# A change to a kernel

A Trainium2 kernel in raw Bass. Each change is traced through the code before it is run; then its result is given, and at the end why.

## The inputs

From the reference program:

~~~python
kernel_name = 'mk_xattn_ffn_d4_seqx_r8_f13c59'
~~~

The reference program's inputs, by name, type and shape:

~~~text
x: float32 [8, 256, 128]
ctx_1024: float32 [8, 256, 128]
mask_BxS2_ik0: int32 [8, 256]
mask_BxS2_bk0: bool [8, 256]
L0_xattn_W_Q: float32 [16, 128, 8]
L0_xattn_W_K: float32 [16, 128, 8]
L0_xattn_W_V: float32 [16, 128, 8]
L0_xattn_g_w: float32 [128, 128]
L0_xattn_g_b: float32 [128]
L0_xattn_out_w: float32 [128, 128]
L0_xattn_out_b: float32 [128]
L0_ffn_router_w: float32 [8, 128]
L0_ffn_router_b: float32 [8]
L0_ffn_w1: float32 [8, 512, 128]
L0_ffn_b1: float32 [8, 512]
L0_ffn_w2: float32 [8, 128, 512]
L0_ffn_b2: float32 [8, 128]
L1_xattn_w_cq: float32 [128]
L1_xattn_b_cq: float32 []
L1_xattn_w_c: float32 [128]
L1_xattn_b_c: float32 []
L1_xattn_w_q: float32 [128]
L1_xattn_b_q: float32 []
L1_xattn_W_l: float32 [128, 512]
L1_xattn_b_l: float32 [128]
L1_ffn_Wr: float32 [128, 8]
L1_ffn_Wu: float32 [7, 128, 512]
L1_ffn_Wg: float32 [7, 128, 512]
L1_ffn_Wd: float32 [7, 512, 128]
L1_ffn_Wu_s: float32 [128, 512]
L1_ffn_Wg_s: float32 [128, 512]
L1_ffn_Wd_s: float32 [512, 128]
L2_xattn_Wq: float32 [128, 128]
L2_xattn_bq: float32 [128]
L2_xattn_Wk: float32 [128, 128]
L2_xattn_bk: float32 [128]
L2_xattn_Wv: float32 [128, 128]
L2_xattn_bv: float32 [128]
L2_xattn_Wo: float32 [128, 128]
L2_xattn_bo: float32 [128]
L2_ffn_w1: float32 [512, 128]
L2_ffn_conv_w: float32 [512, 1, 3]
L2_ffn_conv_b: float32 [512]
L2_ffn_w2: float32 [128, 512]
L3_xattn_ln_x_w: float32 [128]
L3_xattn_ln_x_b: float32 [128]
L3_xattn_ln_l_w: float32 [128]
L3_xattn_ln_l_b: float32 [128]
L3_xattn_Wq: float32 [128, 512]
L3_xattn_Wkv: float32 [128, 1024]
L3_xattn_q_scale: float32 [64]
L3_xattn_k_scale: float32 [64]
L3_xattn_Wo: float32 [512, 128]
L3_xattn_ln_o_w: float32 [128]
L3_xattn_ln_o_b: float32 [128]
L3_ffn_router_w0: float32 [128, 32]
L3_ffn_wg0: float32 [32, 128, 64]
L3_ffn_wu0: float32 [32, 128, 64]
L3_ffn_wd0: float32 [32, 64, 128]
L3_ffn_router_w1: float32 [128, 32]
L3_ffn_wg1: float32 [32, 128, 64]
L3_ffn_wu1: float32 [32, 128, 64]
L3_ffn_wd1: float32 [32, 64, 128]
~~~

## The kernel

This version passes the check below. Parts that the changes do not touch are left out, as marked.

~~~python
from contextlib import ExitStack
import numpy as np
import concourse.bass as bass
from concourse import mybir
F32, BF16, I32, U32, U8 = mybir.dt.float32, mybir.dt.bfloat16, mybir.dt.int32, mybir.dt.uint32, mybir.dt.uint8
R32 = mybir.dt.float32r
ALU = mybir.AluOpType
ACT = mybir.ActivationFunctionType
AX = mybir.AxisListType
P = 128
B, S, D = 8, 256, 128
TILES = B * S // P
# ... lines 13 to 16 left out
ROUND = 1.5 * 2.0 ** 23
# ... lines 18 to 62 left out
L0x.1*2 L0f.0 L0x.2 L0x.3*4 L0f.0*4 L0x.3 L0f.0*3 L0x.2*3 L0x.3*3 L0x.2*2 L0x.3*5 L0f.1 L0f.0*16 L0f.1*4
L0f.0*7 L0f.1*3 L0f.0*15 L1x.0 L0f.1*11 L1x.1 L0f.1 L1x.0*2 L1x.1*2 L0f.1 L1x.0 L0f.1 L0f.0*2 L0f.1 L1x.0
L1x.1 L1x.2 L0f.1 L1x.1 L0f.1 L1x.0*2 L1x.3 L0f.1 L1x.0 L1x.1*2 L0f.1 L1x.1 L1x.2*2 L0f.1 L1x.2 L1x.3*2 L1x.2
L0f.1 L1x.3 L0f.1*2 L1x.3 L0f.1*2 L1x.2*2 L0f.1*2 L1x.3*2 L0f.1 L1x.2 L1x.3 L1f.0 L0f.1*4 L1f.0*7 L0f.1*6
L1x.4 L1f.0*2 L1x.4*2 L1x.5 L1x.4 L1f.0 L1x.5*2 L0f.1*2 L1x.5 L1f.0*2 L1x.4 L1f.0 L1x.6 L1x.5 L1f.0 L1x.4*2
L1f.0 L1x.7 L1f.0*2 L1x.4 L1f.0*2 L1x.6*2 L1f.0 L1x.5*2 L1f.0*2 L1x.6 L1x.5 L1f.0*2 L1x.6 L1f.0 L1x.7*2 L1f.0
L1x.7*2 L1x.6*3 L1x.7*2 L1f.0*4 L2x.0 L1x.7 L2x.1 L1f.1 L2x.0*6 L1f.1*4 L2x.0 L1f.1 L2x.0 L1f.1 L2x.0*3
L1f.1*2 L2x.1*3 L1f.0*2 L1f.1*2 L2x.1*2 L2x.2 L1f.1 L2x.0*7 L1f.1 L2x.1 L1f.1 L2x.0*4 L2x.1*5 L1f.1*2 L2x.2*3
L1f.1*4 L2x.2*2 L2x.1*7 L1f.1 L2x.2 L2x.3 L1f.1*2 L2x.2 L2x.1*4 L1f.1 L2x.2 L1f.1*3 L2x.3*3 L2x.2*3 L2x.3*4
L1f.1*4 L2x.3 L1f.1*2 L2x.3*3 L2x.2*7 L2f.0 L2x.4 L2f.1 L2x.2*4 L2x.3*7 L2f.0*2 L2x.5 L2x.4*3 L2x.3*4 L2f.1*2
# ... lines 73 to 86 left out
L3f.3*2 L3f.2*8 L3f.3*6 L0x.0 L0x.1 L0x.2 L0x.3 L0f.0 L0f.1 L1x.0 L1x.1 L1x.2 L1x.3 L1x.4 L1x.5 L1x.6 L1x.7
# ... lines 88 to 91 left out
L0x.0*5 L0x.1*4 L0x.0*5 L0x.1 L0x.2 L0x.0 L0x.2*3 L0x.0*2 L0x.2 L0x.1*6 L0x.3 L0x.1*2 L0x.3*3 L0f.0*4 L0x.3
L0f.0*4 L0x.2*8 L0x.3*8 L0f.0*12 L0f.1*4 L0f.0*5 L0f.1*4 L0f.0*14 L0f.1*11 L1x.0*3 L0f.1*2 L1x.1*3 L0f.1 L1x.0
L0f.1 L1x.0*2 L1x.1 L0f.1 L1x.0 L0f.1 L1x.1*3 L0f.1 L1x.2*3 L0f.1*2 L1x.3*3 L1x.2 L0f.1*2 L1x.3 L0f.1*2
L1x.2*2 L1x.3*2 L1x.2 L0f.1*2 L1x.3 L0f.1*5 L1f.0*10 L1x.4*3 L1f.0 L1x.5*3 L1x.4 L1f.0*2 L1x.5 L1f.0 L1x.4*2
L1f.0 L1x.4 L1f.0*3 L1x.6*3 L1x.5*2 L1f.0*2 L1x.7*3 L1f.0 L1x.5 L1f.0*2 L1x.6 L1f.0*5 L1x.6*2 L1x.7 L1x.6
L1x.7*3 L2x.0*3 L1f.1*4 L2x.1 L1f.1*2 L2x.1*2 L1f.1*3 L2x.0*14 L1f.1*3 L2x.0 L1f.1 L2x.0*3 L1f.1 L2x.2 L1f.1*2
L2x.2*2 L2x.1*14 L1f.1 L2x.1 L1f.1*5 L2x.1*3 L1f.1*2 L2x.3 L1f.1 L2x.3*2 L1f.1*3 L2x.2*15 L2x.3*14 L2x.2*3
# ... lines 99 to 111 left out
L3f.3*4 L3f.2 L3f.3 L3f.2*5 L3f.3*15 L3f.2 L3f.3*11 L0x.0*2 L0x.1*2 L0x.2*2 L0x.3*2 L0f.0*10 L0f.1*10 L1x.0*2
L1x.1*2 L1x.2*2 L1x.3*2 L1f.0*5 L1x.4*2 L1x.5*2 L1x.6*2 L1x.7*2 L2x.0*3 L1f.1*5 L2x.1*3 L2x.2*3 L2x.3*3
# ... lines 114 to 117 left out
L0x.0 L0x.1 L0x.2 L1x.0 L0x.3 L0f.0*9 L0f.1*9 L0f.0*35 L0f.1*35 L1f.0*8 +L2x L1f.0*22 L2x.0*5 L2x.1 L1f.1*8
L2x.1*4 L2x.2*5 L2x.3*5 L1f.1*22 L2f.0 L2f.1 L2x.4*5 L2x.5*5 L2f.2 L2x.6 L3x.0 L2x.6*4 L2f.3 L2f.4 L2x.7
L3x.0*11 L2x.7*4 L3x.1 L2f.5 L3x.2 L3x.1*11 L2f.6 L2f.7 L3x.3 L3x.2*11 L3x.4 L3x.3*11 L3f.0*9 L3x.5 L3f.0
L3x.4*11 L3f.0*18 L3x.6 L3f.1*9 L3x.5*11 L3f.1 L3f.0*7 L3f.1*18 L3x.7 L3x.6*11 L3f.1*7 L3x.7*11 L3f.2*10
L3f.3*10 L3f.2*25 L3f.3*25 L0x.0*14 L0x.1*14 L0x.2*14 L1x.0*8 L0x.3*14 L0f.0*5 L0f.1*5 L1f.0*3 L2x.0*19
L2x.1*19 L1f.1*3 L2x.2*19 L2x.3*19 L2f.0*17 L2f.1*17 L2x.4*19 L2x.5*19 L2f.2*17 L2x.6*19 L3x.0*27 L2f.3*17
# ... lines 124 to 127 left out
+L2f +L0f +L1x L0f.0*36 L0f.1*9 L0f.0 +L1f L0f.0*4 L0f.1*24 L3x.0 L0f.1*8 L1f.0*9 +L2x L1f.0*20 L1f.1*29 L3x.1
L2f.0 +L3x L3x.2 L3x.3 +L3f L3f.0 L3x.4 L3f.0*20 L3x.5 L3x.6 L3f.0*10 L3f.1*21 L3f.0 L3f.1*2 L3x.7 L3f.1*9
L3f.2*29 L3f.3*9 L3f.2 L3f.3*11 L3f.2*2 L3f.3*12 L0f.0*8 L0f.1*8 L3x.0*38 L1f.0*4 L3x.1*38 L1f.1*4 L2f.0*17
# ... lines 131 to 135 left out
        self.eng, self.sem, self.n, self.waited, self.told = eng, sem, 0, {}, None
    def wait_ge(self, sem, n):
        if n > self.waited.get(sem.name, 0):
            self.waited[sem.name] = n
            self.eng.wait_ge(sem, n)
    def step(self):
        self.n += 1
        self.told = (self.sem, self.n)
        return self.sem, 1
    def tell(self, sem, n):
        self.told = (sem, n)
        return sem, 1
    def settle(self):
        if self.told:
            self.wait_ge(*self.told)
class Arena:
    def __init__(self, ap, words, split_view):
        self.slab, self.split_view, self.words, self.at = ap, split_view, words, 0
    def cut(self, shape, dt=F32):
        n = int(np.prod(shape[1:]))
        words = n if dt in (F32, I32, R32) else (n + 1) // 2 if dt == BF16 else (n + 3) // 4
        words += words % 2
        v = (self.split_view if dt == R32 else self.slab)[0:shape[0], self.at:self.at + words]
# ... lines 159 to 163 left out
        if len(shape) == 3:
            v = v.rearrange("p (a b) -> p a b", a=shape[1])
        if len(shape) == 4:
            v = v.rearrange("p (a b c) -> p a b c", a=shape[1], b=shape[2])
# ... lines 168 to 195 left out
        self.index, self.ap, self.before, self.read = index, ap, before, None
# ... lines 197 to 212 left out
def build(nc, ins, out):
    ctx = ExitStack()
    with ctx:
        sems = {}
        def sem(name):
            if name not in sems:
                sems[name] = ctx.enter_context(nc.semaphore(name))
            return sems[name]
        def sb(name, shape, dt=F32):
            t = ctx.enter_context(nc.sbuf_tensor(name, shape, dt))
            return t[tuple(slice(None) for _ in shape)]
        T, V, A, G, Y = nc.tensor, nc.vector, nc.scalar, nc.gpsimd, nc.sync
        pe, dve, act, pool = (Lane(e, sem(n)) for e, n in (
            (T, "pe_step"), (V, "dve_step"), (A, "act_step"), (G, "pool_step")))
        sync = Lane(Y, None)
# ... lines 228 to 251 left out
        zeros, onesb, before = keep([P, P]), keep([P, P], BF16), keep([P, P], BF16)
        order8, blocks8 = keep([P, 8]), keep([1, 32])
        early = {}
        after_route, after_l2f = slab["G"].at, {}
        routed_rows, routed_made = {}, {}
        for name, blocks, used in (("L0f", 23, 23), ("L1f", 15, 14), ("L3f", 24, 24)):
            for u in (0, 1) if name != "L3f" else ((0, 0), (0, 1), (1, 0), (1, 1)):
                tag = str(u) if name != "L3f" else f"{u[0]}_{u[1]}"
                routed_rows[name, u] = nc.dram_tensor(f"{name}_rows" + tag, (blocks * P, D), F32, kind="Internal").ap()
                routed_made[name, u] = nc.dram_tensor(f"{name}_made" + tag, (used * P, D), F32, kind="Internal").ap()
        x_v = ins["x"].rearrange("b (u p) d -> p (b u) d", p=P)
        c_v = ins["ctx_1024"].rearrange("b (u p) d -> p (b u) d", p=P)
        out_v = out.rearrange("b (u p) d -> p (b u) d", p=P)
        UNITS = {"L0x": 4, "L0f": 2, "L1x": 8, "L1f": 2, "L2x": 8, "L2f": 8, "L3x": 8, "L3f": 4}
        PARTS = {n: 2 if n in ("L0f", "L1f") else 1 for n in LAYERS}
        def loaded(name, n):
            return sem("in_" + name), 16 * n
        def load(name, dst, src):
            Y.dma_start(dst, src).then_inc(sem("in_" + name), 16)
# ... lines 271 to 276 left out
        def x_ready(name, tiles):
            k = LAYERS.index(name)
            if k == 0:
                return loaded(f"x{(tiles - 1) // GT}", 1)
            before = LAYERS[k - 1]
            if before in ROUTED:
                return sem(before + "_added"), (tiles * UNITS[before] * PARTS[before] - 1) // TILES + 1
            return done(before, (tiles * UNITS[before] - 1) // TILES)
        def tile_cols(t):
            return slice(t * P, (t + 1) * P)
        def pick_row(k):
            return identb[:, k:k + 1].to_broadcast([P, P])
        def rsq(cols):
            return rsq_v[:, cols], rsq_y[:, cols], rsq_t[:, cols]
        def rsqrt(lane, v, y, t, root=None, tells=None):
            eng = lane.eng
            lane.settle()
            eng.tensor_scalar(y.bitcast(I32), v.bitcast(I32), -0.5, float(0x5F3759DF), ALU.mult, ALU.add).then_inc(
# ... lines 295 to 331 left out
        def moments(name, u, tiles, tells):
# ... lines 333 to 338 left out
            for j, t in enumerate(tiles):
                V.bn_stats(stats[:, j, :], t).then_inc(*dve.step())
            dve.settle()
            for j in range(len(tiles)):
                V.bn_aggr(moment[k % 2][:, j, :], stats[:, j, :]).then_inc(
                    *(dve.tell(sem("moments"), k + 1) if j == len(tiles) - 1 else dve.step()))
# ... lines 345 to 358 left out
        def scaled_by_pool(name, u, tiles, dsts, tells, twice=()):
            k, n = ln_order[name, u], len(tiles)
# ... lines 361 to 363 left out
            for j in range(n):
                G.tensor_scalar(dsts[j], tiles[j], m[:, j, 0:1], rsq_y[:, first + j:first + j + 1], ALU.subtract,
# ... lines 366 to 405 left out
        def three_parts(rows, part, out, tells):
            pool.settle()
            G.tensor_copy(part[0], rows).then_inc(*pool.step())
            pool.settle()
            G.tensor_tensor(rows, rows, part[0], ALU.subtract).then_inc(*pool.step())
            pool.settle()
            G.tensor_copy(part[1], rows).then_inc(*pool.step())
            pool.settle()
            G.tensor_tensor(rows, rows, part[1], ALU.subtract).then_inc(*pool.step())
# ... lines 415 to 418 left out
            G.tensor_scalar(rows, rows, ident[:, 2:3], None, ALU.mult).then_inc(*pool.step())
            pool.settle()
            G.tensor_tensor(out, part[0], rows, ALU.add).then_inc(*pool.tell(*tells))
        def retention():
            H, HD, R = 16, 8, 4
            cut, cute, cutc, cutw = slab["B"].cut, slab["E"].cut, slab["C"].cut, slab["W"].cut
            w = cut([P, 7, P])
            rows = cut([P, 2, P])
# ... lines 427 to 450 left out
            wide = lambda a: a.unsqueeze(2).to_broadcast([P, GT * H, HD])
# ... lines 452 to 465 left out
            def on_pe(g):
# ... lines 467 to 527 left out
                for i in range(R):
                    bs = [banks.take(N, g, "s", i, r) for r in range(R)]
                    pe.wait_ge(sem("l0x_masked"), R * g + i + 1)
                    for t in range(GT):
                        for r in range(R):
                            if t == 0:
                                pe.wait_ge(*bs[r].clear)
# ... lines 535 to 537 left out
                            if t == GT - 1:
                                m.then_inc(bs[r].full[0])
# ... lines 540 to 548 left out
                T.matmul(b.ap.rearrange("p (t d) -> p t d", t=GT), onesb, rows_of_ret[:, 0:1, :].to_broadcast([P, GT, P]),
# ... lines 550 to 554 left out
                b = banks.take(N, g, "rows")
# ... lines 556 to 572 left out
                T.matmul(b.ap.rearrange("p (t d) -> p t d", t=GT), onesb, rows_of_ret[:, 1:2, :].to_broadcast([P, GT, P]),
# ... lines 574 to 579 left out
            def centre_values():
# ... lines 581 to 584 left out
                V.scalar_tensor_tensor(wv, means.unsqueeze(2).to_broadcast([P, H, HD]), -1.0 / HD, wv, ALU.mult,
                                       ALU.add).then_inc(*dve.tell(sem("constants"), 3))
            def on_dve(g):
                z = sets[g % 2]
                def rotated(key, dst, t0, tells):
                    dve.settle()
                    dve.wait_ge(*tab_in)
                    for j in range(2):
                        b = banks(N, g, key, j)
                        dve.wait_ge(*b.full)
                        V.tensor_tensor(rot[:, j, :].rearrange("p (b s) -> p b s", b=2),
                                        b.ap.rearrange("p (b s) -> p b s", b=2),
                                        tab[:, t0 + j:t0 + j + 1, :].to_broadcast([P, 2, S]),
# ... lines 598 to 613 left out
                V.tensor_tensor(z["state"], b.ap[:, 0:2 * P].rearrange("p (t d) -> p t d", t=2),
                                blockdiag.unsqueeze(1).to_broadcast([P, 2, P]), ALU.mult).then_inc(*dve.tell(*b.read))
                yield
                for i in range(R):
                    for r in range(R):
# ... lines 619 to 621 left out
                        V.tensor_tensor(by_tile(probs[(4 * i + r) % 8]), by_tile(b.ap), causal.unsqueeze(1).to_broadcast([P, GT, P]),
# ... lines 623 to 635 left out
                b = banks(N, g, "rows")
# ... lines 637 to 644 left out
            def on_act(g):
# ... lines 646 to 651 left out
                act.wait_ge(sem("zeroed"), g % 2 + 2)
# ... lines 653 to 680 left out
                b = banks(N, g, "rows")
# ... lines 682 to 690 left out
            def on_pool(g):
                norm_pool(N, g, GT)
                if g == 0:
                    for k, z in enumerate(sets):
                        G.memset(z["VMall"], 0.0).then_inc(*pool.tell(sem("zeroed"), k + 2))
                    pool.wait_ge(*win)
                    pool.wait_ge(*loaded("const", 1))
                    three_parts(rows, parts, rows_of_ret, (sem("l0x_rows"), 1))
# ... lines 699 to 710 left out
        def moe_gelu():
            E, F, K, NB = 8, 512, 2, 23
            FB = F // P
            N = "L0f"
            TU = 2 * GT
# ... lines 716 to 721 left out
            rowsb = cut([P, NB, P])
# ... lines 723 to 728 left out
            sent, made_rows = [routed_rows[N, u] for u in range(2)], [routed_made[N, u] for u in range(2)]
# ... lines 730 to 732 left out
            def on_sync(u):
                def weights(b):
                    n = u * NB + b
                    if n >= 4:
                        sync.wait_ge(*banks(N, (n - 4) // NB, "y", (n - 4) % NB).read)
                    Y.dma_start(ring[n % 4], ins["e0_w"][bass.ds(experts[b], 1), :, :].rearrange(
                        "e p f -> (e p) f")).then_inc(sem(f"l0f_weights{n % 4}"), 16)
                def tokens(h):
                    bs = slice(HALF * h, min(HALF * (h + 1), NB))
                    if u:
                        sync.wait_ge(sem(f"l0f_stored{h}"), 16 * (bs.stop - bs.start) * u)
                    Y.dma_start(rowsb[:, bs, :], sent[u].rearrange("(b p) d -> p b d", p=P)[:, bs, :]).then_inc(
                        sem(f"l0f_rows{h}"), 16)
                def store(b):
                    sync.wait_ge(*banks(N, u, "y", b).read)
                    Y.dma_start(made_rows[u][b * P:(b + 1) * P, :], rowsb[:, b, :]).then_inc(
                        sem(f"l0f_stored{b // HALF}"), 16)
                yield from nothing(u, 8)
                experts = rt.experts_of_blocks(u)
                if u == 0:
                    for b in range(4):
                        weights(b)
                yield from nothing(u, 6)
                if u:
# ... lines 757 to 776 left out
            def on_pe(u):
# ... lines 778 to 794 left out
                def turn(b):
# ... lines 796 to 798 left out
                    T.transpose(k.ap[:, 0:P], rowsb[:, b, :], ident).then_inc(k.full[0])
# ... lines 800 to 832 left out
            def on_dve(u):
                tiles = slice(u * TU, (u + 1) * TU)
# ... lines 835 to 837 left out
                normalise(x[:, tiles, :], xn[:, tiles, :], TU, (sem(N + "_xn"), u + 1))
# ... lines 839 to 851 left out
                def evict(b):
                    k, n = banks(N, u, "y", b), u * NB + b
                    dve.wait_ge(*k.full)
                    V.tensor_tensor(rowsb[:, b, :], k.ap[:, 0:P], b2(n), ALU.add).then_inc(*dve.tell(*k.read))
# ... lines 856 to 908 left out
            def on_pool(u):
                yield from nothing(u, 8)
                rt.send(u, sent[u])
# ... lines 912 to 919 left out
                rt.fetch(u, made_rows[u], got, rt.to)
# ... lines 921 to 923 left out
        class Route:
            T = 2 * GT
            def __init__(self, name, E, choices, blocks, last, cut):
# ... lines 927 to 936 left out
                self.where = cut([P, choices, T])
                self.to = [cut([P, choices, T], I32) for _ in range(2)]
# ... lines 939 to 941 left out
            def wide(self, a):
                return a.unsqueeze(2).to_broadcast([P, self.T, self.E])
            def over_tiles(self, a):
                return a.unsqueeze(1).to_broadcast([P, self.T, self.E])
# ... lines 946 to 962 left out
            def choose(self, u):
# ... lines 964 to 968 left out
                for k in range(self.K):
# ... lines 970 to 972 left out
                    if k == 0:
                        V.tensor_tensor(d, lg, self.wide(tops[0]), ALU.subtract).then_inc(*dve.tell(*b.read))
                        dve.settle()
                        V.scalar_tensor_tensor(v, d, 0.0, order, ALU.is_ge, ALU.mult).then_inc(*dve.step())
                    else:
                        V.tensor_tensor(v, d, self.wide(tops[k]), ALU.subtract).then_inc(*dve.step())
                        dve.settle()
                        V.scalar_tensor_tensor(v, v, 0.0, order, ALU.is_ge, ALU.mult).then_inc(*dve.step())
# ... lines 981 to 1005 left out
            def plan(self, u):
                N, E, T_ = self.name, self.E, self.T
                b = banks(N, u, "count")
                o = b.ap[:, 0:(T_ + 1) * E].rearrange("p (t e) -> p t e", t=T_ + 1)
                dve.wait_ge(*b.full)
                V.tensor_scalar(self.nb, o[:, T_, :], 1.0 / P, 63.5 / P, ALU.mult, ALU.add).then_inc(*dve.step())
                dve.settle()
                V.tensor_scalar(self.nb, self.nb, ROUND, -ROUND, ALU.add, ALU.add).then_inc(*dve.step())
# ... lines 1014 to 1017 left out
                dve.settle()
                V.scalar_tensor_tensor(self.slot, self.over_tiles(self.start), float(P), o[:, 0:T_, :], ALU.mult,
                                       ALU.add).then_inc(*dve.tell(*b.read))
                for k in range(self.K):
                    dve.settle()
                    V.tensor_tensor(self.v, self.slot, self.chosen[k], ALU.mult).then_inc(*dve.step())
                    dve.settle()
                    V.reduce_sum(self.where[:, k, :], self.v, AX.X).then_inc(*dve.step())
                dve.settle()
                V.tensor_copy(self.to[u % 2], self.where).then_inc(*dve.tell(sem(N + "_to"), u + 1))
                if self.last < E - 1:
                    V.scalar_tensor_tensor(self.back[u % 2][:, 0, :], self.who[0], E - self.last - 0.5,
                                           self.where[:, 0, :], ALU.is_ge, ALU.mult).then_inc(*dve.step())
                V.tensor_tensor(self.below, self.end[0:1, :].unsqueeze(1).to_broadcast([1, self.NB, E]),
                                blocks8[0:1, 0:self.NB].unsqueeze(2).to_broadcast([1, self.NB, E]),
                                ALU.is_le).then_inc(*dve.step())
                dve.settle()
                V.reduce_sum(self.block, self.below, AX.X).then_inc(*dve.step())
                dve.settle()
                V.tensor_scalar(self.expert[u % 2][:, 0:self.NB], self.block, float(self.last), None,
# ... lines 1038 to 1044 stand in the diff
                    if t and t * self.K % 8 == 0:
                        pool.wait_ge(sem(f"{self.name}_sent{u}"), 16 * t * self.K)
                    for k in range(self.K):
                        G.indirect_dma_start(
                            rows, bass.IndirectOffsetOnAxis(ap=self.to[u % 2][:, k, t:t + 1].bitcast(U32), axis=0),
                            xn[:, u * self.T + t, :], None).then_inc(sem(f"{self.name}_sent{u}"), 16)
            def fetch(self, u, rows, to, index):
                half = self.T // 2
                for t in range(self.T):
                    if t == half and t * self.K % 8 == 0:
                        pool.wait_ge(sem(f"{self.name}_fetched0"), 16 * half * self.K * (u + 1))
                    for k in range(self.K):
                        G.indirect_dma_start(
                            to[:, k, t, :], None, rows,
# ... lines 1059 to 1070 left out
        def moe_swiglu():
            E, F, NB = 8, 512, 14
            FB = F // P
            N = "L1f"
            TU = 2 * GT
# ... lines 1076 to 1085 left out
            rowsb, rowsT = slab["D"].cut([P, NB, P]), [cc([P, P]) for _ in range(2)]
            hb = [cc([P, F]) for _ in range(2)]
            got = cc([P, 1, TU, P])
            sent, made_rows = [routed_rows[N, u] for u in range(2)], [routed_made[N, u] for u in range(2)]
# ... lines 1090 to 1093 left out
            def on_sync(u):
                def weights(b):
# ... lines 1096 to 1098 left out
                    elif n == 0:
                        sync.wait_ge(*done("L0x", 3))
                    Y.dma_start(ring[n % 4].rearrange("p a f -> p (a f)"),
                                ins["e1_w"][bass.ds(experts[b], 1), :, :].rearrange("e p f -> (e p) f")).then_inc(
                        sem(f"l1f_weights{n % 4}"), 16)
                def tokens(h):
                    bs = slice(h * NB // 2, (h + 1) * NB // 2)
                    if u:
                        sync.wait_ge(sem(f"l1f_stored{h}"), 16 * (bs.stop - bs.start) * u)
                    Y.dma_start(rowsb[:, bs, :], sent[u].rearrange("(b p) d -> p b d", p=P)[:, bs, :]).then_inc(
                        sem(f"l1f_rows{h}"), 16)
                def store(b):
                    sync.wait_ge(*banks(N, u, "y", b).read)
                    Y.dma_start(made_rows[u][b * P:(b + 1) * P, :], rowsb[:, b, :]).then_inc(
                        sem(f"l1f_stored{b // (NB // 2)}"), 16)
                yield from nothing(u, 8)
                if u:
                    yield
                experts = rt.experts_of_blocks(u)
                for b in range(4):
                    weights(b)
                sync.wait_ge(sem(f"{N}_sent{u}"), 16 * TU)
# ... lines 1121 to 1133 left out
            def on_pe(u):
# ... lines 1135 to 1177 left out
                def turn(b):
# ... lines 1179 to 1182 left out
                    T.transpose(k.ap[:, 0:P], rowsb[:, b, :], ident).then_inc(k.full[0])
# ... lines 1184 to 1219 left out
            def on_dve(u):
                tiles = slice(u * TU, (u + 1) * TU)
# ... lines 1222 to 1225 left out
                normalise(x[:, tiles, :], xn[:, tiles, :], TU, (sem(N + "_xn"), u + 1))
# ... lines 1227 to 1241 left out
                for n in range(2 * FB):
                    if n == 2:
# ... lines 1244 to 1248 left out
                        V.tensor_scalar(rt.coef[u % 2][0], rt.who[0], 1.5, 2.0, ALU.is_ge, ALU.mult).then_inc(*dve.step())
# ... lines 1250 to 1285 left out
            def on_act(u):
# ... lines 1287 to 1310 left out
                def made(b):
                    k = banks(N, u, "y", b)
                    act.wait_ge(*k.full)
                    A.activation(rowsb[:, b, :], k.ap[:, 0:P], ACT.Copy).then_inc(*act.tell(*k.read))
# ... lines 1315 to 1342 left out
        def bidaf():
            N = "L1x"
            Wl, cols, bias3, row = keep([P, 4, D]), keep([P, 3]), keep([P, 3]), keep([P, D])
# ... lines 1346 to 1507 left out
            def on_pool(u):
                if u == 0:
                    pool.wait_ge(*win)
                    three_parts(row, parts, row_of_bidaf, (sem("l1x_row"), 1))
                yield from nothing(u, 8)
            return in_sync, on_pe, on_dve, on_act, on_pool
        def attention16():
            H, HD, C = 16, 8, 4
            N = "L2x"
            w, wv = keep([P, 2, C, P]), keep([P, P])
            bcols, rows = keep([P, 2, C]), keep([P, 2, P])
# ... lines 1519 to 1541 left out
            def in_sync():
                sync.wait_ge(*done("L0f", 1))
# ... lines 1544 to 1555 left out
            def on_pe(u):
# ... lines 1557 to 1594 left out
                for c in range(C):
                    bs = [banks.take(N, u, "m", c, j) for j in range(4)]
                    pe.wait_ge(sem("l2x_queries"), 2 * u + c // 2 + 1)
                    for i in range(2):
                        for j in range(4):
                            r = slice(32 * j, 32 * j + 32)
                            if i == 0:
                                pe.wait_ge(*bs[j].clear)
                            m = T.matmul(bs[j].ap[:, i * S:(i + 1) * S], z["QTb"][r, c, tile_cols(i)],
                                         z["KTb"][r, c, :], start=True, stop=True, skip_group_check=True)
                            if i == 1:
                                m.then_inc(bs[j].full[0])
# ... lines 1607 to 1631 left out
                for c in range(C):
                    bs = [banks.take(N, u, "s", c, j) for j in range(4)]
                    pe.wait_ge(*banks(N, u, "nm", c // 2).read)
                    for kt in range(2):
                        for j in range(4):
                            r = slice(32 * j, 32 * j + 32)
                            if kt == 0:
                                pe.wait_ge(*bs[j].clear)
                            m = T.matmul(bs[j].ap[:, kt * S:(kt + 1) * S], z["KT"][r, c, tile_cols(kt)],
                                         z["QT"][r, c, :], start=True, stop=True, skip_group_check=True)
                            if kt == 1:
                                m.then_inc(bs[j].full[0])
# ... lines 1644 to 1675 left out
            def set_up():
# ... lines 1677 to 1695 left out
                for b in quarters(B):
                    G.tensor_tensor(by_batch(negr)[:, b, :], by_batch(keepr)[:, b, :],
                                    flag[:, 0, b].unsqueeze(2).to_broadcast([P, B // 4, S]), ALU.mult).then_inc(
# ... lines 1699 to 1706 left out
                three_parts(rows, parts, rows_of_att, (sem("l2x_rows"), 1))
# ... lines 1708 to 1831 left out
        def bitnet():
# ... lines 1833 to 1859 left out
            def on_sync(u):
                if u == 0:
                    sync.wait_ge(*done("L1f", 1))
# ... lines 1863 to 1866 left out
            def set_free(lane, u):
                lane.wait_ge(*(done(N, u - 2) if u > 1 else done("L1f", 1)))
# ... lines 1869 to 1932 left out
            def set_up():
                dve.wait_ge(*win)
                dve.wait_ge(*done("L1f", 1))
# ... lines 1936 to 1944 left out
                for k in range(2):
                    V.tensor_scalar(wf[:, k, :], wf[:, k, :], wsc[:, k:k + 1], ROUND, ALU.mult, ALU.add).then_inc(
                        *dve.step())
                dve.settle()
                V.tensor_scalar(wf, wf, ROUND, 1.0, ALU.subtract, ALU.min).then_inc(*dve.step())
# ... lines 1950 to 1959 left out
            def on_dve(u):
# ... lines 1961 to 1987 left out
                for t in range(UT):
# ... lines 1989 to 1995 left out
                    V.tensor_scalar(hr, b.ap, q2, ROUND, ALU.mult, ALU.add).then_inc(*dve.tell(*b.read))
# ... lines 1997 to 1999 left out
                    V.tensor_scalar(his[t], hr, ROUND, None, ALU.subtract).then_inc(
# ... lines 2001 to 2048 left out
        def attention8():
# ... lines 2050 to 2065 left out
            for k in range(2):
                K, Q = cut([P, KT4 * 512]), cut([P, 2 * 512]) if k == 0 else xnT[:, 512:1536]
                sets.append(dict(raws=[K[:, n * 512:(n + 1) * 512] for n in range(KT4)] +
                                 [Q[:, n * 512:(n + 1) * 512] for n in range(2)],
                                 K=by_block(K, KT4), Q=by_block(Q, 2), V=cut([P, KT4, H, HD])))
# ... lines 2071 to 2089 left out
            def in_sync():
                sync.wait_ge(*done("L1f", 1))
                sync.wait_ge(*done("L0f", 1))
# ... lines 2093 to 2096 left out
            def on_sync(u):
# ... lines 2098 to 2101 left out
                Y.dma_start(mris[u % 2], ins["bmask_row"][:, u * S:(u + 1) * S]).then_inc(sem(f"l3x_mask{u % 2}"), 16)
# ... lines 2103 to 2107 left out
            def on_pe(u):
# ... lines 2109 to 2150 left out
                for k in range(HB):
                    for i in range(2):
                        bs = [banks.take(N, u, "m", 2 * k + e, i) for e in range(2)]
# ... lines 2154 to 2213 left out
                for n in range(H):
                    k, half = divmod(n, 2)
                    bs = [banks.take(N, u, "s", n, e) for e in range(2)]
# ... lines 2217 to 2288 left out
            def on_dve(u):
# ... lines 2290 to 2357 left out
                both = lambda k: lno[:, k:k + 1, :].to_broadcast([P, 2, D])
# ... lines 2359 to 2369 left out
            def on_act(u):
                z = sets[u % 2]
                K, Q = z["K"], z["Q"]
# ... lines 2373 to 2475 left out
        def moe_small():
            E, K, BR, CHUNK = 32, 2, 64, 4
            SEG, TWO = 2 * GT, 2 * E
            MORE = 16
# ... lines 2480 to 2487 left out
            rowsb = [slab["E"].cut([P, CHUNK, P]) for _ in range(3)]
# ... lines 2489 to 2501 left out
            total, second, block = cut([P, SEG]), cut([P, SEG]), cut([1, MORE])
            where = cut([P, K, SEG])
            to = [cut([P, K, SEG], I32) for _ in range(2)]
            expert = [cut([1, 2 * MORE], I32) for _ in range(2)]
            coef = [cut([P, K, SEG]) for _ in range(2)]
            rowsT = [cut([P, CHUNK * P]) for _ in range(2)]
            hs = [cut([P, CHUNK * BR]) for _ in range(2)]
            slab["C"].at = slab["D"].at = 0
            ring = [[slab["D"].cut([P, 256]) for _ in range(8)], [ctxT[:, j * 256:(j + 1) * 256] for j in range(8)]]
            ys = [slab["C"].cut([P, CHUNK * P]) for _ in range(2)]
            gots = [slab[k].cut([P, 4 * GT, D]) for k in "CE"]
            assert slab["C"].at <= after_l2f["C"] and slab["D"].at <= after_l2f["D"]
            seg = lambda a: a.unsqueeze(2).to_broadcast([P, SEG, E])
            turned = xnT[:, 0:512]
            by_tile = lambda a: a.rearrange("p (t two) e -> p t (two e)", two=2)
            sent, made_rows = ([[a[N, (k, r)] for r in range(2)] for k in range(2)] for a in (routed_rows, routed_made))
            def in_sync():
                sync.wait_ge(*done("L2x", 7))
                load("moe3", wr, ins["r3_w"])
# ... lines 2521 to 2530 stand in the diff
                return rows[r][k * CHUNK * P:(k + 1) * CHUNK * P, :]
            def all_sent(u, r):
                return sem(f"{N}_sent{r}_{u % 2}"), 16 * K * GT * (u // 2 + 1)
            def before_of(u, i, n):
                return divmod(u * STEPS_ + i - n, STEPS_)
            def on_sync(u):
                def rows(i):
                    m = u * STEPS_ + i
                    if m > 2:
                        w, k = before_of(u, i, 3)
                        sync.wait_ge(*banks(N, w, "r", k).full)
                    Y.dma_start(rowsb[m % 3], rows_of(sent[u % 2], i).rearrange("(j p) d -> p j d", p=P)).then_inc(
                        sem(f"l3f_rows{m % 3}"), 16)
                def store(i):
                    m = u * STEPS_ + i
                    sync.wait_ge(*banks(N, u, "y", i).read)
                    if i == 0 and u > 1:
                        sync.wait_ge(*done(N, u - 2))
                    Y.dma_start(rows_of(made_rows[u % 2], i).rearrange("(j p) d -> p j d", p=P),
                                ys[m % 2].rearrange("p (j d) -> p j d", d=D)).then_inc(sem(f"l3f_stored{m % 2}"), 16)
                def weights(c, some=range(8)):
                    n = 4 * u + c
                    if n > 1:
                        w, k = divmod(n - 2, 4)
                        sync.wait_ge(*banks(N, w, "y", ORDER.index(8 + k)).full)
                    for j in some:
                        Y.dma_start(ring[c % 2][j], ins["e3_w"][bass.ds(experts[8 * c + j], 1), :, :].rearrange(
# ... lines 2558 to 2573 left out
                for i in range(3):
                    rows(i)
# ... lines 2576 to 2578 left out
                for i in range(STEPS_):
                    if i + 2 == STEPS_ // 2:
                        sync.wait_ge(*all_sent(u, 1))
                    if 0 < i < STEPS_ - 2:
                        rows(i + 2)
# ... lines 2584 to 2595 left out
            def on_pe(u):
# ... lines 2597 to 2625 left out
                def turn(i):
# ... lines 2627 to 2630 left out
                    for j in range(CHUNK):
                        t = T.transpose(b.ap[:, tile_cols(j)], rowsb[m % 3][:, j, :], ident)
                    t.then_inc(b.full[0])
                def weights_of(i, j, side):
                    c, rs = ORDER[i], slice(64 * side, 64 * side + 64)
                    if c < 8:
                        p = CHUNK * c + j
# ... lines 2638 to 2641 left out
                def up(i):
# ... lines 2643 to 2646 left out
                    for j in range(CHUNK):
                        for k in range(2):
                            for side in range(2):
                                w = weights_of(i, j, side)
                                pe.wait_ge(*w[3])
                                t = T.matmul(b.ap[64 * side:64 * side + 64, (CHUNK * k + j) * BR:(CHUNK * k + j + 1) * BR],
# ... lines 2653 to 2655 left out
                def down(i):
# ... lines 2657 to 2660 left out
                    for j in range(CHUNK):
# ... lines 2662 to 2678 left out
            def choose(u):
                b = banks(N, u, "logits")
                lg = b.ap[:, 0:SEG * E].rearrange("p (s e) -> p s e", e=E)
                rank = order.unsqueeze(1).to_broadcast([P, SEG, E])
# ... lines 2683 to 2690 left out
                V.scalar_tensor_tensor(v, d, 0.0, rank, ALU.is_ge, ALU.mult).then_inc(*dve.step())
# ... lines 2692 to 2703 left out
                V.scalar_tensor_tensor(v, v, 0.0, rank, ALU.is_ge, ALU.mult).then_inc(*dve.step())
# ... lines 2705 to 2712 left out
                V.reduce_sum(total, ex, AX.X).then_inc(*dve.step())
                dve.settle()
                V.reciprocal(total, total).then_inc(*dve.step())
                dve.settle()
                V.tensor_scalar(coef[u % 2][:, 0, :], total, 0.5, None, ALU.mult).then_inc(*dve.step())
                dve.settle()
                V.tensor_tensor(coef[u % 2][:, 1, :], coef[u % 2][:, 0, :], second, ALU.mult).then_inc(*dve.step())
            def plan(u):
                b = banks(N, u, "count")
                o = b.ap[:, 0:(GT + 1) * TWO].rearrange("p (t e) -> p t e", e=TWO)
                wide = lambda a: a.unsqueeze(1).to_broadcast([P, GT, TWO])
# ... lines 2724 to 2726 left out
                V.tensor_scalar(nb, nb, ROUND, ROUND, ALU.add, ALU.subtract).then_inc(*dve.step())
# ... lines 2728 to 2736 left out
                V.scalar_tensor_tensor(delta, start, float(BR), high, ALU.mult, ALU.add).then_inc(*dve.step())
                dve.settle()
                V.scalar_tensor_tensor(slot, o[:, 0:GT, :], BR - 0.5, wide(delta), ALU.is_ge, ALU.mult).then_inc(
# ... lines 2740 to 2743 left out
                V.tensor_tensor(slot, slot, wide(low), ALU.add).then_inc(*dve.step())
                if u > 1:
                    dve.wait_ge(*done(N, u - 2))
                for k in range(K):
                    dve.settle()
                    V.tensor_tensor(by_tile(v), slot, by_tile(chosen[k]), ALU.mult).then_inc(*dve.step())
                    dve.settle()
                    V.reduce_sum(where[:, k, :], v, AX.X).then_inc(*dve.step())
                    dve.settle()
                    V.tensor_copy(to[u % 2][:, k, :], where[:, k, :]).then_inc(*dve.tell(sem("l3f_to"), K * u + k + 1))
                dve.settle()
                for r in range(2):
                    V.tensor_tensor(below, end[0:1, r * E:(r + 1) * E].unsqueeze(1).to_broadcast([1, MORE, E]),
                                    blocks8[0:1, 0:MORE].unsqueeze(2).to_broadcast([1, MORE, E]),
                                    ALU.is_le).then_inc(*dve.step())
                    dve.settle()
                    V.reduce_sum(block, below, AX.X).then_inc(*dve.step())
                    dve.settle()
                    V.tensor_scalar(expert[u % 2][0:1, r * MORE:(r + 1) * MORE], block, float(E - 1), float(r * E),
# ... lines 2763 to 2810 left out
            def on_act(u):
# ... lines 2812 to 2846 left out
                    if i and i % 2 == 0:
                        evict(act, u, i - 1)
                    yield
                evict(act, u, STEPS_ - 1)
                yield
# ... lines 2852 to 2860 stand in the diff
                for r in range(2):
                    if r:
                        pool.wait_ge(*all_sent(u, 0))
                    for k in range(K):
                        pool.wait_ge(sem("l3f_to"), K * u + k + 1)
                        for t in range(GT):
                            G.indirect_dma_start(
                                sent[u % 2][r], bass.IndirectOffsetOnAxis(
                                    ap=to[u % 2][:, k, 2 * t + r:2 * t + r + 1].bitcast(U32), axis=0),
# ... lines 2870 to 2872 left out
                def fetch(r):
# ... lines 2874 to 2878 left out
                    for t in range(GT):
                        for k in range(K):
                            G.indirect_dma_start(
                                gots[u % 2][:, 4 * t + 2 * r + k, :], None, made_rows[u % 2][r], bass.IndirectOffsetOnAxis(
                                    ap=to[u % 2][:, k, 2 * t + r:2 * t + r + 1].bitcast(U32), axis=0)).then_inc(
# ... lines 2884 to 2892 left out
        made = {"L0x": retention(), "L0f": moe_gelu(), "L1x": bidaf(), "L1f": moe_swiglu(), "L2x": attention16(),
# ... lines 2894 to 2925 left out
        def sync_program():
# ... lines 2927 to 2930 left out
            load("const", ident, ins["c_ident"])
            made["L0x"][0]()
            for g in range(1, GROUPS):
                group(g)
            load("ctxt", ctxt, c_v)
# ... lines 2936 to 2948 stand in the diff
                Y.dma_start(out_v[:, g * GT:(g + 1) * GT, :], x[:, g * GT:(g + 1) * GT, :]).then_inc(sem("stored"), 16)
            sync.wait_ge(sem("stored"), 16 * GROUPS)
        pe.wait_ge(*loaded("const", 1))
        pe.wait_ge(sem("constants"), 2)
        tensor_program()
# ... lines 2954 to 2957 left out
        G.memset(zeros, 0.0).then_inc(*pool.tell(sem("zeroed"), 1))
# ... lines 2959 to 2962 left out
def constants():
# ... lines 2964 to 2975 left out
    sign = np.where(np.arange(HD) % 2 == 0, -1.0, 1.0)
    tab = np.zeros((P, 4, S))
# ... lines 2978 to 2984 left out
    m = np.zeros((P, 4 + P + P), np.float32)
# ... lines 2986 to 2999 left out
def layout(i):
# ... lines 3001 to 3008 left out
    row0 = lambda a: np.concatenate([a[None], np.zeros((P - 1, *a.shape), np.float32)])
    row3 = lambda a: np.concatenate([np.broadcast_to(a[None], (3, *a.shape)), np.zeros((P - 3, *a.shape), np.float32)])
# ... lines 3011 to 3024 left out
    in32 = lambda a: np.concatenate([a.reshape(-1, 16, 8), np.zeros((a.size // D, 16, 24), np.float32)],
# ... lines 3026 to 3053 left out
def kernel(**inputs):
# ... lines 3055 to 3058 left out
    aps = {k: nc.dram_tensor(k + "_dram", a.shape, mybir.dt.from_np(a.dtype), kind="ExternalInput").ap()
# ... lines 3060 to 3064 left out
~~~

## The check

Each version is built for the chip and then run in the instruction-level simulator with its race detector on. The run must end, and the outputs must be finite and agree with the reference within bounds. A version can fail by a data race, a semaphore race, a deadlock, NaN or inf, wrong values, a read of memory that it has not written, or a refusal by the build. The simulator fills memory that was never written with NaN and refuses most reads of bytes that still belong to an earlier tile.

## Change 1, to the kernel above

~~~diff
--- before.py
+++ after.py
@@ -1038,7 +1038,6 @@
                                 ALU.min).then_inc(*dve.tell(sem(N + "_expert"), u + 1))
             def send(self, u, rows):
                 pool.wait_ge(sem(self.name + "_to"), u + 1)
-                pool.wait_ge(sem(self.name + "_cleared"), 32)
                 if self.name == "L1f" and u == 0:
                     pool.wait_ge(sem("L0f_fetched1"), 16 * GT * 2 * 2)
                 for t in range(self.T):
@@ -2521,10 +2520,6 @@
                 load("moe3", wg, ins["e3_g"])
                 load("moe3", wu, ins["e3_u"])
                 load("moe3", wd.rearrange("p a d -> p (a d)"), ins["e3_d"])
-                for rows in sent[0] + sent[1]:
-                    n = rows.shape[0] // P
-                    Y.dma_start(rows.rearrange("(n p) d -> p n d", p=P),
-                                zeros.unsqueeze(1).to_broadcast([P, n, P])).then_inc(sem(N + "_cleared"), 16)
             def rows_of(rows, i):
                 c = ORDER[i]
                 r, k = (c // 4, c % 4) if c < 8 else (c // 2 - 4, 4 + c % 2)
@@ -2852,9 +2847,7 @@
                 yield from nothing(u, 8)
             def on_pool(u):
                 yield from nothing(u, 8)
-                if u == 0:
-                    pool.wait_ge(sem(N + "_cleared"), 64)
-                elif u > 1:
+                if u > 1:
                     for k in range(3):
                         m = (u - 1) * STEPS_ - 1 - k
                         pool.wait_ge(sem(f"l3f_rows{m % 3}"), 16 * (m // 3 + 1))
@@ -2936,13 +2929,6 @@
             load("route", before.bitcast(mybir.dt.uint16), ins["c_before"])
             load("route", order8, ins["c_order"])
             load("route", blocks8, ins["c_blocks"])
-            sync.wait_ge(sem("zeroed"), 1)
-            for name in ("L0f", "L1f"):
-                for u in range(2):
-                    rows = routed_rows[name, u]
-                    n = rows.shape[0] // P
-                    Y.dma_start(rows.rearrange("(n p) d -> p n d", p=P),
-                                zeros.unsqueeze(1).to_broadcast([P, n, P])).then_inc(sem(name + "_cleared"), 16)
             stepwise(5, turns(SYNC_TURNS))
             for g in range(GROUPS):
                 sync.wait_ge(*done("L3f", g))
~~~

### Trace

1. The hunks, in order.
   - `send` of class `Route` (L0f, L1f): loses `pool.wait_ge(sem(self.name + "_cleared"), 32)`.
   - `in_sync` of `moe_small` (L3f): loses four DMAs that write `zeros` over every `sent` DRAM tensor, each adding 16 to `L3f_cleared`.
   - `on_pool` of `moe_small`: loses the wait for 64 on `L3f_cleared` at u = 0; `elif u > 1` becomes `if u > 1`.
   - `sync_program`: loses the wait on `zeroed` ≥ 1 and four DMAs that write `zeros` over `routed_rows` of L0f and L1f, with their `_cleared` increments.

2. Semaphores left behind. `L0f_cleared` and `L1f_cleared` had two DMAs each, 2 × 16 = 32, which matches the removed wait. `L3f_cleared` had 4 × 16 = 64, which matches too. Both sides go together, so no printed wait remains on a count that nobody raises. The increment `G.memset(zeros, 0.0).then_inc(*pool.tell(sem("zeroed"), 1))` stays, and waits such as `act.wait_ge(sem("zeroed"), g % 2 + 2)` are still met by the memsets in `on_pool(g)`. No deadlock follows from the printed lines.

3. Who writes the DRAM rows now? `routed_rows[name, u] = nc.dram_tensor(... (blocks * P, D), F32, kind="Internal")`. For L0f and L1f the remaining printed writer is the scatter in `send`: `G.indirect_dma_start(rows, bass.IndirectOffsetOnAxis(ap=self.to[u % 2][:, k, t:t + 1]...), xn[:, u * self.T + t, :], None)`. For each t and k it writes 128 rows, one per token.

4. How many rows does that cover for L0f? B·S = 2048 tokens, TILES = 16, and two units of TU = 2·GT tiles, since `UNITS` gives L0f 2 and their `tiles = slice(u * TU, ...)` cover all 16: TU = 8, GT = 4. With K = 2, one unit sends 8 × 2 × 128 = 2048 rows. The tensor holds 23 × 128 = 2944 rows. So at least 896 rows are never written by the scatter, whatever the routing.

5. Where do the gaps lie? `plan` computes `self.nb` as count/128 + 63.5/128 and then rounds by adding and subtracting ROUND, which is a ceiling to whole blocks per expert. Each expert begins on a block boundary, so an expert whose count is not a multiple of 128 leaves the tail of its last block empty. Up to 16 full blocks of data plus 7 partly padded blocks gives 23, in agreement with NB.

6. Are the gaps read? `tokens(h)` does `Y.dma_start(rowsb[:, bs, :], sent[u].rearrange("(b p) d -> p b d", p=P)[:, bs, :])`, with `bs` covering 0..HALF and HALF..NB. All 23 blocks, hence all 2944 rows, are read. At u = 0, 896 of those rows in DRAM have no writer. The check states that memory never written is filled with NaN and that a read of memory that was not written is a failure. Does the DRAM tensor count? The statement of the check does not exclude Internal DRAM tensors; whether a DMA read is refused outright or merely carries NaN is the remaining question.

7. Could the NaN rows be harmless? The path is `T.transpose(k.ap[:, 0:P], rowsb[:, b, :], ident)`. The Trainium skill's tensor-engine page describes the PE transpose as a matmul with transpose mode on, data as one operand and identity as the other. If treated as pure data movement, a NaN token row becomes a NaN column of the transposed tile; if treated as multiplication and sum, NaN times zero spreads over a whole block. In the first case the expert's matmuls treat tokens as independent columns or rows, so only the empty slots' outputs are NaN. `evict` then writes `rowsb[:, b, :]`, `store(b)` sends it to `made_rows`, and `fetch` gathers only by `rt.to`, the real slots. Under pure movement the final result for real tokens would remain finite.

8. Does the transpose here move or multiply? `ident` is loaded as `c_ident`, and `rowsb` is F32 from `slab["D"].cut([P, NB, P])` or `cut`. For an fp32 transpose the skill speaks of writing the input dtype uncast, and does not say how NaN behaves. That detail does not save the kernel if NaN on the way counts as a fault: outcome E includes NaN "on the way". The finite result in step 7 would still come after a DMA read of unwritten rows in step 6.

9. L1f, for completeness. E = 8, NB = 14, `blocks` = 15, one choice: 8 × 128 = 1024 rows sent, 14 × 128 = 1792 rows read by `tokens`, so 768 unwritten. Block 14 appears to serve rows beyond the `last` expert and is outside the read. Same gap as L0f.

10. L3f. E = 32, BR = 64, 24 blocks of 128 rows per half. K·GT = 8 scatters of 128 rows give 1024 rows per r; `rows_of` reads CHUNK·P = 512 rows at a time over all steps: chunks k = 0..5 of r = 0, 1, thus 3072 rows. At least 2048 are unwritten at u = 0 and u = 1. Later, at u = 2, the old rows of u = 0 remain in some gaps, which is stale but written.

11. Ordering lost with the waits. The removed `_cleared` wait ordered the clears before the scatter; with no clears there is no write-write pair to order. `send` still waits on `_to`, which follows `plan`. `sent` readers still wait on `_sent` (`sync.wait_ge(sem(f"{N}_sent{u}"), 16 * TU)` for L1f, `all_sent` for L3f). The `zeros` wait was used only by the removed DMAs among printed lines of that queue. No race appears.

12. Weighing. Certain on every schedule: unit 0 of L0f reads 2944 rows of which only 2048 are written. It is the first place reached, ahead of L1f and L3f. The fault shows either at the DMA's read of never-written DRAM or as NaN in the PE transpose and its matmul. The bytes are uninitialised before any arithmetic, but a DRAM tensor is only filled with NaN, and a load by DMA carries the NaN into `rowsb`; the first instruction to compute on it is the transpose on TensorE. The stated check refuses reads of bytes belonging to an earlier tile and fills the never-written with NaN, so the expected first report is a non-finite value, with an unwritten-read report the near alternative. The forecast is failure, NaN on the way.

Verdict before the run: it produces NaN or inf (chance of passing: 6 in 100).

### Result

The version produced NaN or inf.

~~~text
NonfiniteError: L0f_rows0 has 28800 nan elements, 14.6484375%
~~~

## Why change 1 failed

Another version passed the same check. Against the failing version (the hunks that bear on the fault; 6 others are left out):

~~~diff
--- before.py
+++ after.py
@@ -1038,6 +1053,7 @@
                                 ALU.min).then_inc(*dve.tell(sem(N + "_expert"), u + 1))
             def send(self, u, rows):
                 pool.wait_ge(sem(self.name + "_to"), u + 1)
+                pool.wait_ge(sem(self.name + "_cleared"), 32)
                 if self.name == "L1f" and u == 0:
                     pool.wait_ge(sem("L0f_fetched1"), 16 * GT * 2 * 2)
                 for t in range(self.T):
@@ -2520,10 +2536,14 @@
                 load("moe3", wg, ins["e3_g"])
                 load("moe3", wu, ins["e3_u"])
                 load("moe3", wd.rearrange("p a d -> p (a d)"), ins["e3_d"])
+                for rows in sent[0] + sent[1]:
+                    n = rows.shape[0] // P
+                    Y.dma_start(rows.rearrange("(n p) d -> p n d", p=P),
+                                zeros.unsqueeze(1).to_broadcast([P, n, P])).then_inc(sem(N + "_cleared"), 16)
             def rows_of(rows, i):
                 c = ORDER[i]
                 r, k = (c // 4, c % 4) if c < 8 else (c // 2 - 4, 4 + c % 2)
-                return rows[r][k * CHUNK * P:(k + 1) * CHUNK * P, :]
+                return by_lane(rows[r])[:, k * CHUNK:(k + 1) * CHUNK, :]
             def all_sent(u, r):
                 return sem(f"{N}_sent{r}_{u % 2}"), 16 * K * GT * (u // 2 + 1)
             def before_of(u, i, n):
@@ -2847,7 +2868,9 @@
                 yield from nothing(u, 8)
             def on_pool(u):
                 yield from nothing(u, 8)
-                if u > 1:
+                if u == 0:
+                    pool.wait_ge(sem(N + "_cleared"), 64)
+                elif u > 1:
                     for k in range(3):
                         m = (u - 1) * STEPS_ - 1 - k
                         pool.wait_ge(sem(f"l3f_rows{m % 3}"), 16 * (m // 3 + 1))
@@ -2929,6 +2952,13 @@
             load("route", before.bitcast(mybir.dt.uint16), ins["c_before"])
             load("route", order8, ins["c_order"])
             load("route", blocks8, ins["c_blocks"])
+            sync.wait_ge(sem("zeroed"), 1)
+            for name in ("L0f", "L1f"):
+                for u in range(2):
+                    rows = routed_rows[name, u]
+                    n = rows.shape[0] // P
+                    Y.dma_start(rows.rearrange("(n p) d -> p n d", p=P),
+                                zeros.unsqueeze(1).to_broadcast([P, n, P])).then_inc(sem(name + "_cleared"), 16)
             stepwise(5, turns(SYNC_TURNS))
             for g in range(GROUPS):
                 sync.wait_ge(*done("L3f", g))
~~~

Likely the first `tokens(0)` load fails: `Y.dma_start(rowsb[:, bs, :], sent[u]...)` at u = 0. The message names `L0f_rows0`, and 28800 / 0.146484375 = 196608 elements, which is 12 blocks of 128 × 128. So HALF is 12 by inference, and 28800 / 128 = 225 of those 1536 rows hold NaN.

After the change only the scatter in `send` writes that tensor: 8 tiles × 2 choices × 128 = 2048 rows of 23 × 128 = 2944. The other 896 are block tails, because `plan` rounds each expert up to whole blocks, and any whole blocks left unused after the last expert. Here 225 lie in the first 12 blocks, leaving 671 for the rest. In the passing kernel the zero-fill DMAs wrote every row, and `send` waited for `_cleared` at 32 before scattering.

The repair restores those DMAs in `sync_program` and that wait, plus the fill and the wait for 64 for L3f. This cures the fault, since every row is written before the scatter. Its new row order also appears in that version but does not fill padding.

The deciding rule comes from the check's statement and the message. Whether a chip is harmed is unclear (not run): padding rows are never fetched, but leftover DRAM passes through a TensorE transpose.

The trace in hindsight. The forecast was right, and for the real cause. Step 6 decided it: 2944 rows read, 2048 written, 896 without a writer; the recount agrees. Step 12 is wrong in "a load by DMA carries the NaN into `rowsb`; the first instruction to compute on it is the transpose": the message names the DRAM tensor `L0f_rows0` itself, with a total of exactly 12 blocks, so the load was caught. The result settles step 6's doubt: Internal DRAM counts, and the report is NaN. Steps 7 and 8 on the transpose stay open. In step 9, 768 is a lower bound, since rows may also land in block 14. The gaps of steps 9 and 10 are filled again in the passing version. HALF stands in left-out lines. Step 5 is loose in "16 full blocks of data plus 7 partly padded blocks": 16 full blocks already hold all 2048 rows. The 23 is only the most that eight rounded-up counts can need, (2048 + 8 × 127) / 128 rounded down, and blocks beyond the last expert's stay unwritten as well.

To carry over. When a zero fill of a scatter target is removed, compare the rows the scatter writes with the rows the later bulk load reads, padding included, even if the padding results are never fetched.
